# A change to a kernel

A Trainium2 kernel in raw Bass. Each change is traced through the code before it is run; then its result is given, and at the end why.

## The kernel

This version passes the check below.

~~~python
from contextlib import ExitStack
import concourse.bass as bass
from concourse import mybir
from concourse.alu_op_type import AluOpType as ALU
F32 = mybir.dt.float32
F32R = mybir.dt.float32r
I32 = mybir.dt.int32
ACT = mybir.ActivationFunctionType
P = 128
BLOCK = 256
SLOTS = 32
QUAD = 4
BANK = 512
HOT = 11
RAW = 2
DENSE = 2
RING = 3
PIECE = 5
EARLY = 2
COVER = {"cols": 2.0, "zt": 1.0, "h1": 0.2, "h2": 0.15, "y": 0.25}
COVER_STAGE = 2.5
COVER_START = 1.5
TAIL_OVER = 3
def build(nc, dense_t, ids, hot_ids, tables, hot_tables, w1, b1, w2, b2, w3, out):
    nf = len(tables)
    nh = len(hot_tables)
    feats = nf + nh + 1
    batch = dense_t.shape[1]
    blocks = batch // BLOCK
    tiles_block = BLOCK // P
    tiles = blocks * tiles_block
    groups = P // QUAD
    groups_block = BLOCK // QUAD
    pairs = feats * (feats - 1) // 2
    d1, d2 = w1.shape[1], w2.shape[1]
    m1, m2 = d1 // P, d2 // P
    assert batch % BLOCK == 0 and 2 * BLOCK == BANK and 2 * groups_block == P and m1 == 4 and m2 == 2
    chunks = [t.shape[0] // P for t in hot_tables]
    chunk_at = [sum(chunks[:j]) for j in range(nh + 1)]
    row_kinds = sorted(set(chunks))
    turn_groups = [list(range(f, min(f + 4, nf))) for f in range(0, nf, 4)]
    n_turn = len(turn_groups)
    per_fill = BANK // (QUAD * feats)
    n_gram = groups // per_fill
    assert n_gram * per_fill == groups
    gram_block = tiles_block * n_gram
    half_pairs, pair_start = [0, 0], []
    for q in range(feats - 1):
        pair_start.append(half_pairs[q % 2])
        half_pairs[q % 2] += feats - 1 - q
    col_groups = [list(range(q, min(q + 8, feats - 1), 2)) for q in range(0, feats - 1, 8)]
    assert (feats - 1) % 2 == 0
    rest = 64
    z_blocks = [[(0, slice(0, half_pairs[0] - rest))], [(1, slice(0, P))],
                [(1, slice(P - rest, half_pairs[1])), (0, slice(half_pairs[0] - rest, half_pairs[0]))]]
    n_kz = len(z_blocks)
    kz = [blk[0][1].stop - blk[0][1].start for blk in z_blocks]
    assert sum(kz) == pairs and max(kz) <= P
    n_cols = len(col_groups)
    tail = ([("cols", g) for g in range(n_cols)] + [("zt", k) for k in range(n_kz)]
            + [("h1", m) for m in range(m1)] + [("h2", m) for m in range(m2)] + [("y", 0)])
    tail_count = {kind: len([1 for key in tail if key[0] == kind]) for kind in ("cols", "zt", "h1", "h2", "y")}
    tail_bank = {key: j % 2 for j, key in enumerate(tail)}
    tail_nth = {key: j // 2 for j, key in enumerate(tail)}
    tail_per = [len([j for j in range(len(tail)) if j % 2 == b]) for b in range(2)]
    layer = {kind: [(part, "hi", k) for k in range(n) for part in ("hi", "lo")]
             + [("hi", "lo", k) for k in range(n)] for kind, n in (("h1", n_kz), ("h2", m1))}
    layer["h1"].insert(0, ("w", "x", 0))
    parts = {"cols": 1, "zt": 1, "h1": -(-len(layer["h1"]) // 2), "h2": -(-len(layer["h2"]) // 2), "y": 1}
    tail_steps = [(key, part) for key in tail for part in range(parts[key[0]])]
    items = blocks * nh
    pieces, item_end = [], []
    for it in range(items):
        n = chunks[it % nh]
        count = -(-n // PIECE)
        cut = [i * n // count for i in range(count + 1)]
        pieces += [(it, cut[i], cut[i + 1]) for i in range(count)]
        item_end.append(len(pieces))
    item_start = [0] + item_end[:-1]
    def ids_pair_end(pair):
        return item_end[min(2 * pair + 1, items - 1)]
    def hot_steps(first, last):
        steps = []
        for p in range(first, last):
            steps.append(("hot", p))
            for pair in range(1, -(-items // 2)):
                if p == ids_pair_end(pair - 1) - RING:
                    steps.append(("ids", pair))
        return steps
    def plan(h):
        tail_of = [("tail", h - 1, *step) for step in tail_steps] if h > 0 else []
        turns = [[("turn", h * tiles_block + k, g) for g in range(n_turn)] for k in range(tiles_block)]
        first = item_start[h * nh + EARLY]
        last = item_end[h * nh + nh - 1]
        n = last - first
        tail_at = [COVER_START]
        for _, _, key, part in tail_of:
            stage_ends = part == parts[key[0]] - 1 and key[1] == tail_count[key[0]] - 1
            tail_at.append(tail_at[-1] + (COVER_STAGE if stage_ends else COVER[key[0]]))
        scale = (n + TAIL_OVER) / tail_at[-1] if tail_of else 0
        left = [(at * scale, step) for step, at in zip(tail_of, tail_at)]
        ends = [i for i in range(n) if first + i + 1 in item_end]
        turn_at = [ends[(g + 1) * len(ends) // n_turn - 1] for g in range(n_turn)]
        steps = []
        for i in range(n):
            while left and left[0][0] <= i:
                steps.append(left.pop(0)[1])
            steps += hot_steps(first + i, first + i + 1)
            steps += [turn for turn, at in zip(turns[0], turn_at) if at == i]
        m = h * gram_block
        for i in range(n_gram):
            while left and left[0][0] <= n + i:
                steps.append(left.pop(0)[1])
            steps += turns[1][i * n_turn // n_gram:(i + 1) * n_turn // n_gram]
            steps.append(("gram", m + i))
        assert len([s for s in steps if s[0] == "tail"]) == len(tail_of)
        m += n_gram
        a, b = (item_start[(h + 1) * nh], item_end[(h + 1) * nh + EARLY - 1]) if h + 1 < blocks else (0, 0)
        for i in range(n_gram):
            steps.append(("gram", m + i))
            steps += hot_steps(a + i * (b - a) // n_gram, a + (i + 1) * (b - a) // n_gram)
        steps.append(("xt free", h))
        return steps
    first_steps = [("ids", 0)] + hot_steps(0, item_end[EARLY - 1])
    order = first_steps + [step for h in range(blocks) for step in plan(h)]
    fills = [("hot", pieces[s[1]][0]) if s[0] == "hot" else s for s in order
             if s[0] == "turn" or (s[0] == "hot" and s[1] == item_start[pieces[s[1]][0]])]
    fill_no = {step: n for n, step in enumerate(fills)}
    def pieces_made():
        made, nxt, used, pair = [], 0, -1, -1
        for step in order:
            if step[0] == "hot":
                used = step[1]
            elif step[0] == "ids":
                pair = step[1]
            end = min(used + RING + 1, ids_pair_end(pair) if pair >= 0 else 0)
            made.append(list(range(nxt, max(nxt, end))))
            nxt = max(nxt, end)
        assert nxt == len(pieces)
        return made
    with ExitStack() as ctx:
        def sb(name, shape, dt=F32):
            return ctx.enter_context(nc.sbuf_tensor(name, shape, dt))
        def psum(name, shape):
            return ctx.enter_context(nc.psum_tensor(name, shape, F32))
        def sem(name):
            return ctx.enter_context(nc.semaphore(name))
        ident = sb("ident", [P, P])
        ids_sb = sb("ids_sb", [P, tiles, nf], I32)
        raw = [sb(f"raw{k}", [P, nf, P]) for k in range(RAW)]
        xt = sb("xt", [P, BLOCK, SLOTS])
        dense_sb = [sb(f"dense_sb{k}", [P, BLOCK]) for k in range(DENSE)]
        y_sb = sb("y_sb", [1, 2, BLOCK])
        hot_hi = sb("hot_hi", [P, chunk_at[nh], P], F32R)
        hot_lo = sb("hot_lo", [P, chunk_at[nh], P], F32R)
        ids_raw = sb("ids_raw", [P, 2, BLOCK], I32)
        ids_row = sb("ids_row", [P, 2, BLOCK], F32R)
        pick = sb("pick", [P, P], F32R)
        row_no = {n: sb(f"row_no{n}", [P, n]) for n in row_kinds}
        onehot = sb("onehot", [P, RING, PIECE, BLOCK], F32R)
        gram = sb("gram", [P, feats - 1, groups_block])
        z = sb("z", [P, QUAD, half_pairs[0]])
        h1 = sb("h1", [P, m1, BLOCK])
        h2 = sb("h2", [P, m2, BLOCK])
        with nc.sbuf_tensor("table_home", [P, 2 * (n_kz * d1 + m1 * d2 + n_kz * BLOCK + m1 * BLOCK)], F32) as table_home:
            pass
        split_weights = sb("split_weights", [P, 2 * (n_kz * d1 + m1 * d2)], F32R)
        zt_hi = sb("zt_hi", [P, n_kz, BLOCK], F32R)
        zt_lo = sb("zt_lo", [P, n_kz, BLOCK], F32R)
        h1_hi = sb("h1_hi", [P, m1, BLOCK], F32R)
        h1_lo = sb("h1_lo", [P, m1, BLOCK], F32R)
        w1z_hi, w1z_lo, w2_hi, w2_lo = (
            split_weights[:, at:at + n * width].rearrange("p (k n) -> p k n", k=n)
            for at, n, width in ((0, n_kz, d1), (n_kz * d1, n_kz, d1), (2 * n_kz * d1, m1, d2),
                                 (2 * n_kz * d1 + m1 * d2, m1, d2)))
        w1d_sb = sb("w1d_sb", [P, d1])
        w3_sb = sb("w3_sb", [P, m2])
        b1_sb = sb("b1_sb", [P, m1])
        b2_sb = sb("b2_sb", [P, m2])
        flat = [raw[1][:, :, :].rearrange("p a b -> p (a b)"), table_home[:, :],
                h1[:, :, :].rearrange("p m n -> p (m n)"), gram[:, :, :].rearrange("p q g -> p (q g)")]
        homes = [(0, 0)] + [(1, 10 * P * n) for n in range(5)] + [(2, 0), (3, 0)] + [(1, 10 * P * n) for n in (5, 0, 1)]
        homes = homes[:nh]
        hot_in = [flat[b][:, at:at + n * P] for (b, at), n in zip(homes, chunks)]
        home_free = [max([i + 1 for i in range(j) if homes[i] == homes[j]], default=0) for j in range(nh)]
        raw_home, _, h1_home, gram_home = (max([j + 1 for j in range(nh) if homes[j][0] == b], default=0) for b in range(4))
        w1z_in = [h1[:, 0:2, :], h1[:, 2:4, :], h2[:, :, :]]
        w2_in = [z[:, :, :].rearrange("p s c -> p (s c)")[:, 0:2 * d2],
                 h1[:, 0:2, :].rearrange("p m n -> p (m n)")]
        weight_parts = [(w1z_hi[0:n, k, :], w1z_lo[0:n, k, :], w1z_in[k][0:n, :, :].rearrange("p m n -> p (m n)"))
                        for k, n in enumerate(kz)]
        weight_parts += [(*(part[:, 2 * k:2 * k + 2, :].rearrange("p k n -> p (k n)") for part in (w2_hi, w2_lo)), w2_in[k])
                         for k in range(2)]
        n_weights = 8
        x_ps = [psum(f"x_ps{b}", [P, BANK]) for b in range(3)]
        ids_ps = psum("ids_ps", [P, 2, BLOCK])
        gram_ps = [psum(f"gram_ps{b}", [P, BANK]) for b in range(2)]
        tail_ps = [psum(f"tail_ps{b}", [P, BANK]) for b in range(2)]
        ids_in = sem("ids_in")
        rows_in = [[sem(f"rows_in{k}_{g}") for g in range(n_turn)] for k in range(RAW)]
        last_in = [[sem(f"last_in{k}_{g}") for g in range(n_turn)] for k in range(RAW)]
        hot_landed = [sem(f"hot_landed{j}") for j in range(nh)]
        ids_raw_in = [sem(f"ids_raw_in{k}") for k in range(2)]
        ids_raw_cleared = sem("ids_raw_cleared")
        dense_in = [sem(f"dense_in{k}") for k in range(DENSE)]
        weights_in = sem("weights_in")
        rest_weights_in = sem("rest_weights_in")
        weights_rounded = sem("weights_rounded")
        weights_split = sem("weights_split")
        odd_copied = sem("odd_copied")
        even_copied = sem("even_copied")
        rest_turned = sem("rest_turned")
        zt_rounded = sem("zt_rounded")
        zt_split = sem("zt_split")
        h1_rounded = sem("h1_rounded")
        h1_split = sem("h1_split")
        ident_ready = sem("ident_ready")
        consts_ready = sem("consts_ready")
        hot_rounded = sem("hot_rounded")
        hot_split = sem("hot_split")
        ids_row_ready = sem("ids_row_ready")
        pick_ready = sem("pick_ready")
        xt_cleared = sem("xt_cleared")
        ids_full = sem("ids_full")
        piece_ready = sem("piece_ready")
        piece_used = sem("piece_used")
        turn_full = [sem(f"turn_full{k}") for k in range(RAW)]
        x_copied = sem("x_copied")
        dense_copied = sem("dense_copied")
        gram_full = sem("gram_full")
        gram_act = sem("gram_act")
        gram_dve = sem("gram_dve")
        tail_full = {kind: sem(f"{kind}_full") for kind in tail_count}
        tail_copied = [sem(f"tail_copied{b}") for b in range(2)]
        y_copied = sem("y_copied")
        y_stored = [sem(f"y_stored{k}") for k in range(2)]
        block = ctx.enter_context(nc.Block())
        def reach(eng, which, value):
            if value > 0:
                eng.wait_ge(which, value)
        def gram_copy(eng, copy, done, quads, m):
            eng.wait_ge(gram_full, m + 1)
            h, i = divmod(m, gram_block)
            if i == 0:
                reach(eng, tail_full["cols"], h * n_cols)
                if h == 0:
                    reach(eng, hot_split, gram_home)
            for s in quads:
                rows = slice(32 * s, 32 * s + 32)
                src = gram_ps[m % 2][rows, 0:per_fill * QUAD * feats].rearrange(
                    "p (g c) -> p c g", g=per_fill)[:, s * feats:(s + 1) * feats - 1, :]
                last = copy(gram[rows, :, per_fill * i:per_fill * (i + 1)], src)
            last.then_inc(done, 1)
        def pairs_copy(copy, j, odd):
            rows = slice(odd * groups_block, (odd + 1) * groups_block)
            for c, even in enumerate(col_groups[j]):
                q = even + odd
                src = tail_ps[tail_bank["cols", j]][rows, c * P:(c + 1) * P].rearrange(
                    "g (s p) -> g s p", s=QUAD)[:, :, q + 1:feats]
                last = copy(z[rows, :, pair_start[q]:pair_start[q] + feats - 1 - q], src)
            return last
        def tail_copy(act, h, key):
            copy = nc.scalar.copy
            kind, j = key
            bank = tail_bank[key]
            ps = tail_ps[bank]
            act.wait_ge(tail_full[kind], h * tail_count[kind] + j + 1)
            if kind == "cols":
                last = pairs_copy(copy, j, 0)
                if h == blocks - 1:
                    last.then_inc(even_copied, 1)
                    act.wait_ge(even_copied, j + 1)
                    act.wait_ge(odd_copied, j + 1)
                    act.sem_inc(tail_copied[bank], 1)
                    return
                last = pairs_copy(copy, j, 1)
            elif kind == "zt":
                src = ps[0:kz[j], 0:BLOCK].rearrange("p (s g) -> p g s", s=QUAD)
                copy(zt_hi[0:kz[j], j, :].rearrange("p (g s) -> p g s", s=QUAD), src).then_inc(zt_rounded, 1)
                return
            elif kind == "h1":
                bias = b1_sb[:, j:j + 1]
                nc.scalar.activation(h1_hi[:, j, :], ps[:, 0:BLOCK], ACT.Relu, bias=bias).then_inc(h1_rounded, 1)
                last = nc.scalar.activation(h1[:, j, :], ps[:, 0:BLOCK], ACT.Relu, bias=bias)
            elif kind == "h2":
                last = nc.scalar.activation(h2[:, j, :], ps[:, 0:BLOCK], ACT.Relu, bias=b2_sb[:, j:j + 1])
            else:
                reach(act, y_stored[h % 2], 16 * (h // 2))
                copy(y_sb[0:1, h % 2, :], ps[0:1, 0:BLOCK]).then_inc(y_copied, 1)
                act.wait_ge(y_copied, h + 1)
                act.sem_inc(tail_copied[bank], 1)
                return
            last.then_inc(tail_copied[bank], 1)
        def tail_split(dve, h, key):
            kind, j = key
            bank = tail_bank[key]
            if kind == "zt":
                dve.wait_ge(zt_rounded, h * n_kz + j + 1)
                src = tail_ps[bank][0:kz[j], 0:BLOCK].rearrange("p (s g) -> p g s", s=QUAD)
                hi, lo = (part[0:kz[j], j, :].rearrange("p (g s) -> p g s", s=QUAD) for part in (zt_hi, zt_lo))
                nc.vector.tensor_tensor(lo, src, hi.bitcast(F32), ALU.subtract).then_inc(zt_split, 1)
                dve.wait_ge(zt_split, h * n_kz + j + 1)
                dve.sem_inc(tail_copied[bank], 1)
            elif kind == "h1":
                dve.wait_ge(tail_copied[bank], h * tail_per[bank] + tail_nth[key] + 1)
                nc.vector.tensor_tensor(h1_lo[:, j, :], h1[:, j, :], h1_hi[:, j, :].bitcast(F32),
                                        ALU.subtract).then_inc(h1_split, 1)
        @block.sync
        def _(sp):
            def dense_load(h):
                sp.dma_start(dense_sb[h % DENSE][:, :], dense_t[:, h * BLOCK:(h + 1) * BLOCK]).then_inc(
                    dense_in[h % DENSE], 16)
            def ids_load(h):
                sp.dma_start(ids_raw[0:nh, h % 2, :], hot_ids[:, h * BLOCK:(h + 1) * BLOCK]).then_inc(ids_raw_in[h % 2], 16)
            sp.dma_start(ids_sb[:, :, :], ids).then_inc(ids_in, 16)
            sp.wait_ge(ids_raw_cleared, 1)
            for h in range(2):
                ids_load(h)
            for j in range(nh):
                reach(sp, hot_split, home_free[j])
                sp.dma_start(hot_in[j], hot_tables[j].rearrange("(p c) d -> p (c d)", p=P)).then_inc(hot_landed[j], 16)
                if j == EARLY:
                    dense_load(0)
            reach(sp, hot_split, h1_home)
            for k, n in enumerate(kz):
                sp.dma_start(w1z_in[k][0:n, :, :].rearrange("p m n -> p (m n)"),
                             w1[sum(kz[:k]):sum(kz[:k + 1]), :]).then_inc(weights_in, 16)
            sp.dma_start(w1d_sb[:, :], w1[pairs:pairs + P, :]).then_inc(weights_in, 16)
            sp.dma_start(w3_sb[:, :], w3).then_inc(weights_in, 16)
            sp.dma_start(b1_sb[:, :], b1).then_inc(weights_in, 16)
            sp.dma_start(b2_sb[:, :], b2).then_inc(weights_in, 16)
            for k, landed in ((0, weights_in), (1, rest_weights_in)):
                if k == 1:
                    for h in range(1, DENSE):
                        dense_load(h)
                    sp.wait_ge(weights_split, 1)
                sp.dma_start(w2_in[k].rearrange("p (k n) -> p k n", k=2),
                             w2.rearrange("(k p) n -> p k n", p=P)[:, 2 * k:2 * k + 2, :]).then_inc(landed, 16)
            for h in range(blocks):
                if h + 2 < blocks:
                    sp.wait_ge(ids_row_ready, h + 1)
                    ids_load(h + 2)
                if h + DENSE < blocks:
                    sp.wait_ge(tail_full["h1"], (h + 1) * m1)
                    sp.wait_ge(dense_copied, h + 1)
                    dense_load(h + DENSE)
                sp.wait_ge(y_copied, h + 1)
                sp.dma_start(out[:, h * BLOCK:(h + 1) * BLOCK], y_sb[0:1, h % 2, :]).then_inc(y_stored[h % 2], 16)
            for k in range(2):
                sp.wait_ge(y_stored[k], 16 * (blocks // 2))
        @block.gpsimd
        def _(pool):
            nc.gpsimd.memset(ids_raw[:, :, :], 0).then_inc(ids_raw_cleared, 1)
            nc.gpsimd.memset(ident[:, :], 0.0).then_inc(consts_ready, 1)
            pool.wait_ge(consts_ready, 1)
            nc.gpsimd.affine_select(out=ident[:, :], in_=ident[:, :], compare_op=ALU.not_equal, fill=1.0, base=0,
                                    pattern=[[-1, P]], channel_multiplier=1).then_inc(ident_ready, 1)
            for n in row_kinds:
                nc.gpsimd.iota(row_no[n][:, :], pattern=[[1, n]], base=0, channel_multiplier=n,
                               allow_small_or_imprecise_dtypes=True).then_inc(consts_ready, 1)
            pool.wait_ge(ids_in, 16)
            for t in range(tiles):
                k = t % RAW
                if t == 1:
                    reach(pool, hot_split, raw_home)
                for g, fs in enumerate(turn_groups):
                    reach(pool, turn_full[k], (t // RAW - 1) * n_turn + g + 1)
                    if g > 0:
                        pool.wait_ge(rows_in[k][g - 1], (t // RAW + 1) * (16 * (len(turn_groups[g - 1]) - 1)))
                    elif t > 0:
                        pool.wait_ge(rows_in[(t - 1) % RAW][n_turn - 1],
                                     ((t - 1) // RAW + 1) * (16 * (len(turn_groups[n_turn - 1]) - 1)))
                    for f in fs:
                        nc.gpsimd.indirect_dma_start(
                            out=raw[k][:, f, :], out_offset=None, in_=tables[f],
                            in_offset=bass.IndirectOffsetOnAxis(ap=ids_sb[:, t, f:f + 1], axis=0),
                        ).then_inc(last_in[k][g] if f == fs[-1] else rows_in[k][g], 16)
        @block.tensor
        def _(pe):
            def x_free(n):
                reach(pe, x_copied, n - (len(x_ps) - 1) if n > 0 else 0)
                return x_ps[n % len(x_ps)]
            def turn_rows(t, g):
                k = t % RAW
                ps = x_free(fill_no["turn", t, g])
                pe.wait_ge(rows_in[k][g], (t // RAW + 1) * (16 * (len(turn_groups[g]) - 1)))
                pe.wait_ge(last_in[k][g], (t // RAW + 1) * 16)
                for c, f in enumerate(turn_groups[g]):
                    last = nc.tensor.transpose(ps[:, c * P:(c + 1) * P], raw[k][:, f, :], ident[:, :])
                last.then_inc(turn_full[k], 1)
            def hot_ids_spread(pair):
                if pair > 0:
                    pe.wait_ge(piece_ready, ids_pair_end(pair - 1))
                pe.wait_ge(ids_row_ready, min(2 * pair + 1, items - 1) // nh + 1)
                for it in range(2 * pair, min(2 * pair + 2, items)):
                    h, j = divmod(it, nh)
                    last = nc.tensor.matmul(ids_ps[:, it % 2, :], pick[:, j:j + 1].to_broadcast([P, P]),
                                            ids_row[:, h % 2, :], start=True, stop=True)
                last.then_inc(ids_full, 1)
            def hot_piece(p):
                it, a, b = pieces[p]
                j = it % nh
                n = fill_no["hot", it]
                ps = (x_free(n) if a == 0 else x_ps[n % len(x_ps)])[:, 0:BLOCK]
                if it < nh and a == 0:
                    pe.wait_ge(hot_split, j + 1)
                pe.wait_ge(piece_ready, p + 1)
                for c in range(a, b):
                    for table in (hot_hi, hot_lo):
                        last = nc.tensor.matmul(ps, table[:, chunk_at[j] + c, :], onehot[:, p % RING, c - a, :],
                                                start=(c == 0 and table is hot_hi),
                                                stop=(c == chunks[j] - 1 and table is hot_lo))
                last.then_inc(piece_used, 1)
            def products(m):
                h, i = divmod(m, gram_block)
                if i % n_gram == 0:
                    t = h * tiles_block + i // n_gram
                    pe.wait_ge(x_copied, max(fill_no["turn", t, n_turn - 1], fill_no["hot", h * nh + nh - 1]) + 1)
                    pe.wait_ge(dense_copied, h + 1)
                for done in (gram_act, gram_dve):
                    reach(pe, done, m - 1)
                for g in range(per_fill):
                    b = (i * per_fill + g) * QUAD
                    col = g * QUAD * feats
                    last = nc.tensor.matmul(gram_ps[m % 2][:, col:col + QUAD * feats],
                                            xt[:, b:b + QUAD, :].rearrange("p b f -> p (b f)"),
                                            xt[:, b:b + QUAD, 0:feats], start=True, stop=True)
                last.then_inc(gram_full, 1)
            def tail_has(kind, h):
                for b in range(2):
                    nth = [tail_nth[key] for key in tail if key[0] == kind and tail_bank[key] == b]
                    if nth:
                        pe.wait_ge(tail_copied[b], h * tail_per[b] + max(nth) + 1)
            def tail_step(h, key, part):
                kind, j = key
                bank = tail_bank[key]
                ps = tail_ps[bank]
                if part == 0:
                    if j == 0:
                        if kind == "cols":
                            for done in (gram_act, gram_dve):
                                pe.wait_ge(done, (h + 1) * gram_block)
                        elif kind == "zt":
                            tail_has("cols", h)
                    reach(pe, tail_copied[bank], h * tail_per[bank] + tail_nth[key])
                if kind == "cols":
                    for c, q in enumerate(col_groups[j]):
                        last = nc.tensor.transpose(ps[:, c * P:(c + 1) * P],
                                                   gram[:, q:q + 2, :].rearrange("p q g -> p (q g)"), ident[:, :])
                elif kind == "zt":
                    for n, (odd, of) in enumerate(z_blocks[j]):
                        if n > 0:
                            last.then_inc(rest_turned, 1)
                            pe.wait_ge(rest_turned, h + 1)
                        rows = slice(odd * groups_block, (odd + 1) * groups_block)
                        for s in range(QUAD):
                            last = nc.tensor.transpose(
                                ps[0:of.stop - of.start, s * groups_block:(s + 1) * groups_block],
                                z[rows, s, of], ident[rows, rows])
                elif kind in layer:
                    products_of = layer[kind]
                    w = slice(j * P, (j + 1) * P)
                    for n in range(2 * part, min(2 * part + 2, len(products_of))):
                        a, b, k = products_of[n]
                        if j == 0 and a == "hi":
                            if kind == "h1":
                                pe.wait_ge(zt_rounded if b == "hi" else zt_split, h * n_kz + k + 1)
                            else:
                                pe.wait_ge(h1_rounded if b == "hi" else h1_split, h * m1 + k + 1)
                        if b == "x":
                            weights, moving = w1d_sb[:, w], dense_sb[h % DENSE][:, :]
                        elif kind == "h1":
                            weights = {"hi": w1z_hi, "lo": w1z_lo}[a][0:kz[k], k, w]
                            moving = {"hi": zt_hi, "lo": zt_lo}[b][0:kz[k], k, :]
                        else:
                            weights = {"hi": w2_hi, "lo": w2_lo}[a][:, k, w]
                            moving = {"hi": h1_hi, "lo": h1_lo}[b][:, k, :]
                        last = nc.tensor.matmul(ps[:, 0:BLOCK], weights, moving,
                                                start=(n == 0), stop=(n == len(products_of) - 1))
                else:
                    for c in range(m2):
                        h2_bank = tail_bank["h2", c]
                        pe.wait_ge(tail_copied[h2_bank], h * tail_per[h2_bank] + tail_nth["h2", c] + 1)
                        last = nc.tensor.matmul(ps[0:1, 0:BLOCK], w3_sb[:, c:c + 1], h2[:, c, :],
                                                start=(c == 0), stop=(c == m2 - 1))
                if part == parts[kind] - 1:
                    last.then_inc(tail_full[kind], 1)
            pe.wait_ge(ident_ready, 1)
            pe.wait_ge(pick_ready, 1)
            for kind, *what in order:
                if kind == "ids":
                    hot_ids_spread(*what)
                elif kind == "hot":
                    hot_piece(*what)
                elif kind == "turn":
                    turn_rows(*what)
                elif kind == "tail":
                    if what == [0, *tail_steps[0]]:
                        pe.wait_ge(weights_in, n_weights * 16)
                        pe.wait_ge(weights_split, len(weight_parts))
                    tail_step(*what)
                elif kind == "gram":
                    products(*what)
            for step in tail_steps:
                tail_step(blocks - 1, *step)
        @block.scalar
        def _(act):
            copy = nc.scalar.copy
            def hot_round(j):
                act.wait_ge(hot_landed[j], 16)
                copy(hot_hi[:, chunk_at[j]:chunk_at[j + 1], :].rearrange("p c d -> p (c d)"), hot_in[j]).then_inc(
                    hot_rounded, 1)
            def hot_copy(it):
                h, j = divmod(it, nh)
                act.wait_ge(piece_used, item_end[it])
                if it == 0:
                    act.wait_ge(xt_cleared, 1)
                copy(xt[:, :, nf + j], x_ps[fill_no["hot", it] % len(x_ps)][:, 0:BLOCK]).then_inc(x_copied, 1)
                if j == 0:
                    act.wait_ge(dense_in[h % DENSE], (h // DENSE + 1) * 16)
                    copy(xt[:, :, nf + nh], dense_sb[h % DENSE][:, :]).then_inc(dense_copied, 1)
            for j in range(EARLY):
                hot_round(j)
            waiting, next_round = [], EARLY
            for kind, *what in order:
                if kind == "hot":
                    it = pieces[what[0]][0]
                    if what[0] == item_start[it] and next_round < nh:
                        hot_round(next_round)
                        next_round += 1
                    if what[0] + 1 == item_end[it]:
                        if it >= nh and it % nh < EARLY:
                            waiting.append(it)
                        else:
                            hot_copy(it)
                elif kind == "xt free":
                    if waiting:
                        act.wait_ge(gram_full, (what[0] + 1) * gram_block)
                    for it in waiting:
                        hot_copy(it)
                    waiting = []
                    if what[0] == 0:
                        act.wait_ge(weights_in, n_weights * 16)
                        act.wait_ge(hot_split, nh)
                        for n, (hi, _, src) in enumerate(weight_parts):
                            if n == len(weight_parts) - 1:
                                act.wait_ge(rest_weights_in, 16)
                            copy(hi, src).then_inc(weights_rounded, 1)
                elif kind == "turn":
                    t, g = what
                    fs = turn_groups[g]
                    act.wait_ge(turn_full[t % RAW], t // RAW * n_turn + g + 1)
                    b = (t % tiles_block) * P
                    src = x_ps[fill_no["turn", t, g] % len(x_ps)][:, 0:len(fs) * P].rearrange("p (f b) -> p b f", b=P)
                    copy(xt[:, b:b + P, fs[0]:fs[-1] + 1], src).then_inc(x_copied, 1)
                elif kind == "tail":
                    h, key, part = what
                    if part == parts[key[0]] - 1:
                        tail_copy(act, h, key)
                elif kind == "gram":
                    gram_copy(act, copy, gram_act, (0, 1), *what)
            for key in tail:
                tail_copy(act, blocks - 1, key)
        @block.vector
        def _(dve):
            copy = nc.vector.tensor_copy
            def hot_residue(j):
                dve.wait_ge(hot_rounded, j + 1)
                part = slice(chunk_at[j], chunk_at[j + 1])
                nc.vector.tensor_tensor(hot_lo[:, part, :].rearrange("p c d -> p (c d)"), hot_in[j],
                                        hot_hi[:, part, :].rearrange("p c d -> p (c d)").bitcast(F32),
                                        ALU.subtract).then_inc(hot_split, 1)
            def make_piece(p):
                it, a, b = pieces[p]
                if p == item_start[it]:
                    if it < nh:
                        hot_residue(it)
                    dve.wait_ge(ids_full, it // 2 + 1)
                reach(dve, piece_used, p + 1 - RING)
                n = b - a
                nc.vector.tensor_tensor(onehot[:, p % RING, 0:n, :],
                                        ids_ps[:, it % 2, :].unsqueeze(1).to_broadcast([P, n, BLOCK]),
                                        row_no[chunks[it % nh]][:, a:b].unsqueeze(2).to_broadcast([P, n, BLOCK]),
                                        ALU.is_equal).then_inc(piece_ready, 1)
            def ids_round(h):
                dve.wait_ge(ids_raw_in[h % 2], (h // 2 + 1) * 16)
                copy(ids_row[:, h % 2, :], ids_raw[:, h % 2, :]).then_inc(ids_row_ready, 1)
            dve.wait_ge(ids_raw_cleared, 1)
            ids_round(0)
            dve.wait_ge(ident_ready, 1)
            copy(pick[:, :], ident[:, :]).then_inc(pick_ready, 1)
            dve.wait_ge(consts_ready, 1 + len(row_kinds))
            nc.vector.memset(xt[:, :, feats:], 0.0).then_inc(xt_cleared, 1)
            rounded = 1
            for (kind, *what), made in zip(order, pieces_made()):
                if kind == "ids" and rounded <= min(2 * what[0] + 3, items - 1) // nh:
                    ids_round(rounded)
                    rounded += 1
                if kind == "tail":
                    h, key, part = what
                    if part == parts[key[0]] - 1:
                        tail_split(dve, h, key)
                elif kind == "gram":
                    gram_copy(dve, copy, gram_dve, (2, 3), *what)
                elif kind == "xt free" and what[0] == 0:
                    for n, (hi, lo, src) in enumerate(weight_parts):
                        dve.wait_ge(weights_rounded, n + 1)
                        nc.vector.tensor_tensor(lo, src, hi.bitcast(F32), ALU.subtract).then_inc(weights_split, 1)
                for p in made:
                    make_piece(p)
            for key in tail:
                if key[0] == "cols":
                    dve.wait_ge(tail_full["cols"], (blocks - 1) * n_cols + key[1] + 1)
                    pairs_copy(copy, key[1], 1).then_inc(odd_copied, 1)
                tail_split(dve, blocks - 1, key)
def kernel(**inputs):
    import numpy as np
    import concourse.bacc as bacc
    from concourse.bass_utils import run_bass_kernel_spmd
    batch, n_tables = inputs["ids"].shape
    rows = [inputs[f"tbl_{f}"].shape[0] for f in range(n_tables)]
    hot = sorted(range(n_tables), key=lambda f: rows[f])[:HOT]
    cold = [f for f in range(n_tables) if f not in hot]
    order = cold + hot + [n_tables]
    start = [i * (n_tables + 1) - i * (i + 1) // 2 for i in range(n_tables + 1)]
    halves = [[start[min(a, b)] + abs(a - b) - 1 for n, a in list(enumerate(order))[h:-1:2] for b in order[n + 1:]]
              for h in range(2)]
    rest = len(halves[0]) - 64
    pair_rows = halves[0][:rest] + halves[1][:P] + halves[0][rest:] + halves[1][P:]
    w1 = np.asarray(inputs["W_top1"])
    ids = np.asarray(inputs["ids"])
    arrays = {
        "dense_t": inputs["r_dense_x"].T,
        "ids": ids[:, cold].reshape(batch // P, P, len(cold)).transpose(1, 0, 2),
        "hot_ids": ids[:, hot].T,
        "w1": np.concatenate([w1[pair_rows], w1[len(pair_rows):]]),
        "b1": np.asarray(inputs["b_top1"]).reshape(-1, P).T,
        "w2": inputs["W_top2"],
        "b2": np.asarray(inputs["b_top2"]).reshape(-1, P).T,
        "w3": np.asarray(inputs["W_top3"]).reshape(-1, P).T,
    }
    for f in range(n_tables):
        table = np.asarray(inputs[f"tbl_{f}"])
        if f in hot:
            table = np.concatenate([table, np.zeros((-rows[f] % P, table.shape[1]), table.dtype)])
        arrays[f"tbl_{f}"] = table
    arrays = {n: np.ascontiguousarray(a) for n, a in arrays.items()}
    nc = bacc.Bacc("TRN2", target_bir_lowering=False, num_devices=1, dynamic_dma_scratch_size=4096)
    ap = {n: nc.dram_tensor(f"in_{n}", a.shape, mybir.dt.from_np(a.dtype), kind="ExternalInput").ap()
          for n, a in arrays.items()}
    y = nc.dram_tensor("y_out", (1, batch), F32, kind="ExternalOutput").ap()
    build(nc, ap["dense_t"], ap["ids"], ap["hot_ids"], [ap[f"tbl_{f}"] for f in cold], [ap[f"tbl_{f}"] for f in hot],
          ap["w1"], ap["b1"], ap["w2"], ap["b2"], ap["w3"], y)
    r = run_bass_kernel_spmd(nc, [{f"in_{n}": a for n, a in arrays.items()}], core_ids=[0])
    return r.results[0]["y_out"].reshape(batch, 1)
~~~

## The check

Each version is built for the chip and then run in the instruction-level simulator with its race detector on. The run must end, and the outputs must be finite and agree with the reference within bounds. A version can fail by a data race, a semaphore race, a deadlock, NaN or inf, wrong values, a read of memory that it has not written, or a refusal by the build. The simulator fills memory that was never written with NaN and refuses most reads of bytes that still belong to an earlier tile.

## Change 1, to the kernel above

~~~diff
--- before.py
+++ after.py
@@ -17,6 +17,7 @@
 RING = 3
 PIECE = 5
 EARLY = 2
+BURST = 3
 COVER = {"cols": 2.0, "zt": 1.0, "h1": 0.2, "h2": 0.15, "y": 0.25}
 COVER_STAGE = 2.5
 COVER_START = 1.5
@@ -68,6 +69,15 @@
     layer["h1"].insert(0, ("w", "x", 0))
     parts = {"cols": 1, "zt": 1, "h1": -(-len(layer["h1"]) // 2), "h2": -(-len(layer["h2"]) // 2), "y": 1}
     tail_steps = [(key, part) for key in tail for part in range(parts[key[0]])]
+    assert RAW * nf % BURST == 0
+    def is_last(t, f):
+        return (t * nf + f) % BURST == BURST - 1
+    def lead_count(t, g, upto=None):
+        fs = turn_groups[g]
+        full = len([f for f in fs if not is_last(t, f)])
+        return t // RAW * full + len([f for f in fs if not is_last(t, f) and (upto is None or f <= upto)])
+    def last_count(t, g):
+        return (t // RAW + 1) * len([f for f in turn_groups[g] if is_last(t, f)])
     items = blocks * nh
     pieces, item_end = [], []
     for it in range(items):
@@ -82,10 +92,8 @@
     def hot_steps(first, last):
         steps = []
         for p in range(first, last):
+            steps += [("ids", pair) for pair in range(2, -(-items // 2)) if p == ids_pair_end(pair - 2)]
             steps.append(("hot", p))
-            for pair in range(1, -(-items // 2)):
-                if p == ids_pair_end(pair - 1) - RING:
-                    steps.append(("ids", pair))
         return steps
     def plan(h):
         tail_of = [("tail", h - 1, *step) for step in tail_steps] if h > 0 else []
@@ -121,7 +129,7 @@
             steps += hot_steps(a + i * (b - a) // n_gram, a + (i + 1) * (b - a) // n_gram)
         steps.append(("xt free", h))
         return steps
-    first_steps = [("ids", 0)] + hot_steps(0, item_end[EARLY - 1])
+    first_steps = [("ids", 0), ("ids", 1)] + hot_steps(0, item_end[EARLY - 1])
     order = first_steps + [step for h in range(blocks) for step in plan(h)]
     fills = [("hot", pieces[s[1]][0]) if s[0] == "hot" else s for s in order
              if s[0] == "turn" or (s[0] == "hot" and s[1] == item_start[pieces[s[1]][0]])]
@@ -150,11 +158,12 @@
         raw = [sb(f"raw{k}", [P, nf, P]) for k in range(RAW)]
         xt = sb("xt", [P, BLOCK, SLOTS])
         dense_sb = [sb(f"dense_sb{k}", [P, BLOCK]) for k in range(DENSE)]
-        y_sb = sb("y_sb", [1, 2, BLOCK])
+        y_sb = sb("y_sb", [1, BLOCK])
         hot_hi = sb("hot_hi", [P, chunk_at[nh], P], F32R)
         hot_lo = sb("hot_lo", [P, chunk_at[nh], P], F32R)
-        ids_raw = sb("ids_raw", [P, 2, BLOCK], I32)
+        ids_raw = sb("ids_raw", [P, BLOCK], I32)
         ids_row = sb("ids_row", [P, 2, BLOCK], F32R)
+        ids_wide = sb("ids_wide", [P, 2, 2, BLOCK])
         pick = sb("pick", [P, P], F32R)
         row_no = {n: sb(f"row_no{n}", [P, n]) for n in row_kinds}
         onehot = sb("onehot", [P, RING, PIECE, BLOCK], F32R)
@@ -197,10 +206,10 @@
         gram_ps = [psum(f"gram_ps{b}", [P, BANK]) for b in range(2)]
         tail_ps = [psum(f"tail_ps{b}", [P, BANK]) for b in range(2)]
         ids_in = sem("ids_in")
-        rows_in = [[sem(f"rows_in{k}_{g}") for g in range(n_turn)] for k in range(RAW)]
+        lead_in = [[sem(f"lead_in{k}_{g}") for g in range(n_turn)] for k in range(RAW)]
         last_in = [[sem(f"last_in{k}_{g}") for g in range(n_turn)] for k in range(RAW)]
         hot_landed = [sem(f"hot_landed{j}") for j in range(nh)]
-        ids_raw_in = [sem(f"ids_raw_in{k}") for k in range(2)]
+        ids_raw_in = sem("ids_raw_in")
         ids_raw_cleared = sem("ids_raw_cleared")
         dense_in = [sem(f"dense_in{k}") for k in range(DENSE)]
         weights_in = sem("weights_in")
@@ -222,6 +231,7 @@
         pick_ready = sem("pick_ready")
         xt_cleared = sem("xt_cleared")
         ids_full = sem("ids_full")
+        ids_copied = sem("ids_copied")
         piece_ready = sem("piece_ready")
         piece_used = sem("piece_used")
         turn_full = [sem(f"turn_full{k}") for k in range(RAW)]
@@ -233,7 +243,7 @@
         tail_full = {kind: sem(f"{kind}_full") for kind in tail_count}
         tail_copied = [sem(f"tail_copied{b}") for b in range(2)]
         y_copied = sem("y_copied")
-        y_stored = [sem(f"y_stored{k}") for k in range(2)]
+        y_stored = sem("y_stored")
         block = ctx.enter_context(nc.Block())
         def reach(eng, which, value):
             if value > 0:
@@ -285,8 +295,8 @@
             elif kind == "h2":
                 last = nc.scalar.activation(h2[:, j, :], ps[:, 0:BLOCK], ACT.Relu, bias=b2_sb[:, j:j + 1])
             else:
-                reach(act, y_stored[h % 2], 16 * (h // 2))
-                copy(y_sb[0:1, h % 2, :], ps[0:1, 0:BLOCK]).then_inc(y_copied, 1)
+                reach(act, y_stored, 16 * h)
+                copy(y_sb[:, :], ps[0:1, 0:BLOCK]).then_inc(y_copied, 1)
                 act.wait_ge(y_copied, h + 1)
                 act.sem_inc(tail_copied[bank], 1)
                 return
@@ -311,16 +321,17 @@
                 sp.dma_start(dense_sb[h % DENSE][:, :], dense_t[:, h * BLOCK:(h + 1) * BLOCK]).then_inc(
                     dense_in[h % DENSE], 16)
             def ids_load(h):
-                sp.dma_start(ids_raw[0:nh, h % 2, :], hot_ids[:, h * BLOCK:(h + 1) * BLOCK]).then_inc(ids_raw_in[h % 2], 16)
+                sp.dma_start(ids_raw[0:nh, :], hot_ids[:, h * BLOCK:(h + 1) * BLOCK]).then_inc(ids_raw_in, 16)
             sp.dma_start(ids_sb[:, :, :], ids).then_inc(ids_in, 16)
             sp.wait_ge(ids_raw_cleared, 1)
-            for h in range(2):
-                ids_load(h)
+            ids_load(0)
             for j in range(nh):
                 reach(sp, hot_split, home_free[j])
                 sp.dma_start(hot_in[j], hot_tables[j].rearrange("(p c) d -> p (c d)", p=P)).then_inc(hot_landed[j], 16)
                 if j == EARLY:
                     dense_load(0)
+                    sp.wait_ge(ids_row_ready, 1)
+                    ids_load(1)
             reach(sp, hot_split, h1_home)
             for k, n in enumerate(kz):
                 sp.dma_start(w1z_in[k][0:n, :, :].rearrange("p m n -> p (m n)"),
@@ -337,20 +348,19 @@
                 sp.dma_start(w2_in[k].rearrange("p (k n) -> p k n", k=2),
                              w2.rearrange("(k p) n -> p k n", p=P)[:, 2 * k:2 * k + 2, :]).then_inc(landed, 16)
             for h in range(blocks):
-                if h + 2 < blocks:
+                if h > 0 and h + 1 < blocks:
                     sp.wait_ge(ids_row_ready, h + 1)
-                    ids_load(h + 2)
+                    ids_load(h + 1)
                 if h + DENSE < blocks:
                     sp.wait_ge(tail_full["h1"], (h + 1) * m1)
                     sp.wait_ge(dense_copied, h + 1)
                     dense_load(h + DENSE)
                 sp.wait_ge(y_copied, h + 1)
-                sp.dma_start(out[:, h * BLOCK:(h + 1) * BLOCK], y_sb[0:1, h % 2, :]).then_inc(y_stored[h % 2], 16)
-            for k in range(2):
-                sp.wait_ge(y_stored[k], 16 * (blocks // 2))
+                sp.dma_start(out[:, h * BLOCK:(h + 1) * BLOCK], y_sb[:, :]).then_inc(y_stored, 16)
+            sp.wait_ge(y_stored, 16 * blocks)
         @block.gpsimd
         def _(pool):
-            nc.gpsimd.memset(ids_raw[:, :, :], 0).then_inc(ids_raw_cleared, 1)
+            nc.gpsimd.memset(ids_raw[:, :], 0).then_inc(ids_raw_cleared, 1)
             nc.gpsimd.memset(ident[:, :], 0.0).then_inc(consts_ready, 1)
             pool.wait_ge(consts_ready, 1)
             nc.gpsimd.affine_select(out=ident[:, :], in_=ident[:, :], compare_op=ALU.not_equal, fill=1.0, base=0,
@@ -365,16 +375,16 @@
                     reach(pool, hot_split, raw_home)
                 for g, fs in enumerate(turn_groups):
                     reach(pool, turn_full[k], (t // RAW - 1) * n_turn + g + 1)
-                    if g > 0:
-                        pool.wait_ge(rows_in[k][g - 1], (t // RAW + 1) * (16 * (len(turn_groups[g - 1]) - 1)))
-                    elif t > 0:
-                        pool.wait_ge(rows_in[(t - 1) % RAW][n_turn - 1],
-                                     ((t - 1) // RAW + 1) * (16 * (len(turn_groups[n_turn - 1]) - 1)))
                     for f in fs:
+                        n = t * nf + f
+                        if n % BURST == 0:
+                            for lead in range(max(n - BURST, 0), n - 1):
+                                tl, fl = divmod(lead, nf)
+                                pool.wait_ge(lead_in[tl % RAW][fl // 4], 16 * lead_count(tl, fl // 4, fl))
                         nc.gpsimd.indirect_dma_start(
                             out=raw[k][:, f, :], out_offset=None, in_=tables[f],
                             in_offset=bass.IndirectOffsetOnAxis(ap=ids_sb[:, t, f:f + 1], axis=0),
-                        ).then_inc(last_in[k][g] if f == fs[-1] else rows_in[k][g], 16)
+                        ).then_inc(last_in[k][g] if is_last(t, f) else lead_in[k][g], 16)
         @block.tensor
         def _(pe):
             def x_free(n):
@@ -383,14 +393,13 @@
             def turn_rows(t, g):
                 k = t % RAW
                 ps = x_free(fill_no["turn", t, g])
-                pe.wait_ge(rows_in[k][g], (t // RAW + 1) * (16 * (len(turn_groups[g]) - 1)))
-                pe.wait_ge(last_in[k][g], (t // RAW + 1) * 16)
+                pe.wait_ge(lead_in[k][g], 16 * lead_count(t, g))
+                reach(pe, last_in[k][g], 16 * last_count(t, g))
                 for c, f in enumerate(turn_groups[g]):
                     last = nc.tensor.transpose(ps[:, c * P:(c + 1) * P], raw[k][:, f, :], ident[:, :])
                 last.then_inc(turn_full[k], 1)
             def hot_ids_spread(pair):
-                if pair > 0:
-                    pe.wait_ge(piece_ready, ids_pair_end(pair - 1))
+                reach(pe, ids_copied, pair)
                 pe.wait_ge(ids_row_ready, min(2 * pair + 1, items - 1) // nh + 1)
                 for it in range(2 * pair, min(2 * pair + 2, items)):
                     h, j = divmod(it, nh)
@@ -519,6 +528,11 @@
                 if j == 0:
                     act.wait_ge(dense_in[h % DENSE], (h // DENSE + 1) * 16)
                     copy(xt[:, :, nf + nh], dense_sb[h % DENSE][:, :]).then_inc(dense_copied, 1)
+            def ids_copy(pair):
+                act.wait_ge(ids_full, pair + 1)
+                if pair > 1:
+                    act.wait_ge(piece_ready, ids_pair_end(pair - 2))
+                copy(ids_wide[:, pair % 2, :, :], ids_ps[:, :, :]).then_inc(ids_copied, 1)
             for j in range(EARLY):
                 hot_round(j)
             waiting, next_round = [], EARLY
@@ -533,6 +547,8 @@
                             waiting.append(it)
                         else:
                             hot_copy(it)
+                elif kind == "ids":
+                    ids_copy(*what)
                 elif kind == "xt free":
                     if waiting:
                         act.wait_ge(gram_full, (what[0] + 1) * gram_block)
@@ -575,16 +591,16 @@
                 if p == item_start[it]:
                     if it < nh:
                         hot_residue(it)
-                    dve.wait_ge(ids_full, it // 2 + 1)
+                    dve.wait_ge(ids_copied, it // 2 + 1)
                 reach(dve, piece_used, p + 1 - RING)
                 n = b - a
                 nc.vector.tensor_tensor(onehot[:, p % RING, 0:n, :],
-                                        ids_ps[:, it % 2, :].unsqueeze(1).to_broadcast([P, n, BLOCK]),
+                                        ids_wide[:, it // 2 % 2, it % 2, :].unsqueeze(1).to_broadcast([P, n, BLOCK]),
                                         row_no[chunks[it % nh]][:, a:b].unsqueeze(2).to_broadcast([P, n, BLOCK]),
                                         ALU.is_equal).then_inc(piece_ready, 1)
             def ids_round(h):
-                dve.wait_ge(ids_raw_in[h % 2], (h // 2 + 1) * 16)
-                copy(ids_row[:, h % 2, :], ids_raw[:, h % 2, :]).then_inc(ids_row_ready, 1)
+                dve.wait_ge(ids_raw_in, (h + 1) * 16)
+                copy(ids_row[:, h % 2, :], ids_raw[:, :]).then_inc(ids_row_ready, 1)
             dve.wait_ge(ids_raw_cleared, 1)
             ids_round(0)
             dve.wait_ge(ident_ready, 1)
@@ -645,7 +661,7 @@
             table = np.concatenate([table, np.zeros((-rows[f] % P, table.shape[1]), table.dtype)])
         arrays[f"tbl_{f}"] = table
     arrays = {n: np.ascontiguousarray(a) for n, a in arrays.items()}
-    nc = bacc.Bacc("TRN2", target_bir_lowering=False, num_devices=1, dynamic_dma_scratch_size=4096)
+    nc = bacc.Bacc("TRN2", target_bir_lowering=False, num_devices=1, dynamic_dma_scratch_size=2048)
     ap = {n: nc.dram_tensor(f"in_{n}", a.shape, mybir.dt.from_np(a.dtype), kind="ExternalInput").ap()
           for n, a in arrays.items()}
     y = nc.dram_tensor("y_out", (1, batch), F32, kind="ExternalOutput").ap()
~~~

### Trace

1. Hunks in order.
 - `BURST = 3`, `is_last`, `lead_count`, `last_count`: new grouping of the gather DMAs.
 - `hot_steps`, `first_steps`: ("ids", pair) moves to just before the first piece of pair-1; pairs 0 and 1 open the order.
 - `y_sb` and `ids_raw` shrink to one slot; `ids_wide` [P,2,2,256] is new.
 - Semaphores: `lead_in` replaces `rows_in`; `ids_raw_in` and `y_stored` become single; `ids_copied` is new.
 - ACT y copy, SP loads, the SP block loop, the final store wait, the Pool memset and the Pool waits are rewritten.
 - PE `turn_rows` and `hot_ids_spread` change waits; ACT gains `ids_copy`; DVE `make_piece` reads `ids_wide`; `ids_round` uses the single slot.
 - DMA scratch goes from 4096 to 2048.

2. Sizes. The inputs are not printed. If nf = 15 then feats = 27, which fits `(feats - 1) % 2 == 0`, four turn groups (the last of 3), `per_fill` = 512 // 108 = 4 and `n_gram` = 8. nh = 11 is fixed by `HOT`. `blocks` is batch // 256, also not printed; the loop guards `h + 2 < blocks` and `h + DENSE < blocks` are meaningful only for at least 3 blocks.

3. Space per partition. `ids_wide` adds 4 x 256 x 4 = 4096 bytes. `y_sb` gives back 1024 and `ids_raw` 1024. The scratch gives back 2048 if it counts bytes per partition. The net is 0, so the SBUF total does not grow on that reading. Semaphores: two removed, one added.

4. `ids_ps` and `ids_wide`. ACT reads one PSUM bank (2 x 256 fp32 = 2 KiB) and writes fp32 SBUF, legal for ScalarE. Can PE overwrite the bank during the read? `reach(pe, ids_copied, pair)` demands all copies up to pair-1. Can ACT overwrite a slot still being read? For pair 2 it waits `piece_ready >= ids_pair_end(0)`, so every piece of pair 0 is finished. DVE waits `ids_copied >= it // 2 + 1` before reading. Both directions are ordered, and DVE no longer touches that bank.

5. Start-up. PE issues spread(0), then needs `ids_copied` 1 for spread(1). ACT has done hot_round(0) and (1), then ids_copy(0), which needs only `ids_full` 1. ids_copy(1) has no piece wait. DVE makes pieces 0 to 2 after `ids_copied` 1. If a third item appears among those pieces, its `hot_rounded` 3 comes from ACT's hot_round(2) at the first hot step, which needs only a table load. The start moves.

6. Steady spread. For pair p, ACT waits for all pieces of pair p-2. The step sits after the last hot step of pair p-2 in `order`, so PE's uses of those pieces precede it and DVE's ring can advance. That introduces no cycle.

7. `ids_raw`. Load 0 comes after the memset. Load 1 waits `ids_row_ready` 1, so block 0 was read. DVE waits 16, 32, 48 on one semaphore, but only one load is ever in flight, so these counts are unambiguous. `y_sb` likewise: ACT waits `y_stored >= 16 * h`, all earlier stores.

8. When does load 2 get issued? SP loop: at h=0 the `h > 0` test fails, so no ids load. With `h + DENSE < blocks`, SP waits `tail_full["h1"] >= 4` and `dense_copied`, loads dense 2, then `sp.wait_ge(y_copied, 1)`. Only at h=1 does it run `ids_load(2)`. The old loop issued `ids_load(2)` at h=0, ahead of these waits. So load 2 now follows the y copy of block 0.

9. When is load 2 needed? DVE calls `ids_round(2)` at the first ids step with `min(2*w + 3, items - 1) // 11 >= 2`, which for items >= 33 means w = 10 (23 // 11 = 2). By the new `hot_steps`, ("ids", 10) stands before piece `ids_pair_end(8)` = `item_end[17]`, the first piece of item 18, block 1, j = 7. There DVE waits `ids_raw_in >= 48`.

10. Where is y of block 0 in `order`? It is a tail step in plan(1). `tail_at` sums to 1.5 + 8.5 (4 cols) + 4.5 (3 zt) + 6.3 (20 h1 steps) + 4.15 (12 h2 steps) + 2.5 = 27.45, and y stands at 24.95. The scale is (n + 3) / 27.45, so y falls at about 0.91 (n + 3). The loop covers items 13 to 21, and tables are sorted by rows, so chunk counts ascend with j: item 18 is the sixth of nine and starts at or before roughly 5/9 of n. So y, and the last h1 step (ending near 0.67 (n + 3)), come after ("ids", 10).

11. Can PE and ACT reach y while DVE stands in `ids_round(2)`? At that step `used` is the last piece of item 17, and DVE has made at most RING = 3 pieces beyond it. PE's `hot_piece` waits `piece_ready >= p + 1`, so it stops a few pieces into item 18 or 19. The tail also needs DVE's `tail_split`: h1 needs `zt_split`, and h2 needs `h1_split`. The h1 splits lie after ("ids", 10) in DVE's order. So `y_copied` stays 0.

12. The cycle: DVE waits for `ids_load(2)`; SP waits for `y_copied` 1 (indeed first for `tail_full["h1"]` 4); ACT's y copy waits for PE's y product; PE waits for DVE. No other line issues `ids_load(2)`. This holds on every schedule with three or more blocks.

13. Pool waits. At n=3 the loop waits `lead_in[0][0] >= 16` and then `>= 32`, with f=0 and f=1 both in flight on that semaphore. Is this a semaphore race? The Trainium skill's DMA page says that two DMAs in flight sharing one semaphore can meet an intermediate count together. The 16 wait is redundant, since 32 follows at once and covers both. At n=9 the waits are 32 then 48, the same shape. It is a possible finding of the detector, but nothing reads data on the strength of the partial count.

14. PE's row waits are totals: g0 waits 48 leads and 16 last; g2 waits 32 leads and 32 last (f 8 and 11). The next RAW round is gated by `turn_full`, so those totals are unambiguous. Whether 2048 bytes of scratch holds a burst of three plus one last is not decided by the printed lines.

15. Weighing. The hang of steps 8 to 12 is certain once blocks >= 3; the partial count of step 13 is met earlier, but only perhaps judged a race. The forecast is a deadlock, with DVE held in `ids_round(2)`.

Verdict before the run: it deadlocks (chance of passing: 7 in 100).

### Result

The version failed with a semaphore race.

~~~text
SemaphoreRace: Pool (I-151) waits for semaphore $101 lead_in0_0 >= 16, which can be met by Pool (I-143) (incremented it to 16) and also by Pool (I-146) (incremented it to 32): on hardware the wait may pass after either.
~~~

## Trying a fix

Step 13 found it: at n=3 Pool's wait `lead_in0_0 >= 16` (I-151) can be met by either gather of f=0 (I-143) or f=1 (I-146). The repair waits once per semaphore, for the burst's total. Steps 8 to 12 hold too, so `ids_load(2)` moves ahead of y's wait.

~~~diff
--- before.py
+++ after.py
@@ -349,7 +349,7 @@
                              w2.rearrange("(k p) n -> p k n", p=P)[:, 2 * k:2 * k + 2, :]).then_inc(landed, 16)
             for h in range(blocks):
-                if h > 0 and h + 1 < blocks:
-                    sp.wait_ge(ids_row_ready, h + 1)
-                    ids_load(h + 1)
+                if h + 2 < blocks:
+                    sp.wait_ge(ids_row_ready, h + 2)
+                    ids_load(h + 2)
                 if h + DENSE < blocks:
                     sp.wait_ge(tail_full["h1"], (h + 1) * m1)
@@ -379,7 +379,10 @@
                         n = t * nf + f
                         if n % BURST == 0:
+                            landed = {}
                             for lead in range(max(n - BURST, 0), n - 1):
                                 tl, fl = divmod(lead, nf)
-                                pool.wait_ge(lead_in[tl % RAW][fl // 4], 16 * lead_count(tl, fl // 4, fl))
+                                landed[tl % RAW, fl // 4] = 16 * lead_count(tl, fl // 4, fl)
+                            for (kl, gl), count in landed.items():
+                                pool.wait_ge(lead_in[kl][gl], count)
                         nc.gpsimd.indirect_dma_start(
                             out=raw[k][:, f, :], out_offset=None, in_=tables[f],
~~~

Each remaining `lead_in` wait counts every lead issued so far on that semaphore, so no partial count is left; leads in two groups still get two waits. `ids_load(h + 2)` waits for `ids_round(h + 1)`, whose load went out one iteration earlier, so the single `ids_raw` slot is free and block 2 no longer needs y of block 0. The risks are a fault hidden behind the race, such as the halved DMA scratch; the counts favour a pass. Chance of passing: 80 in 100.

The patched version passed the check.

The run confirms that the patched program ends without a reported race; it was not run on a chip. The Pool hunk drops a redundant wait and leaves the point where Pool goes on unchanged, so that hunk only quiets the check. Its waits are for each semaphore's running total, not "for the burst's total": at n=9 the wait is for 48, while that burst's two leads add 32. The `ids_load` hunk mends the traced hang, though no run tested it alone. Nothing of the change is given up. The forecast's "whose load went out one iteration earlier" fails at h=0: `ids_load(1)` is issued before the block loop.

## Why change 1 failed

The deciding rule is the one that the message applies: an increment that a wait did not count, but that can meet it in place of one that it counted, races when it is ordered neither after the wait nor after the increments that the wait counted. At the wait for 16, the increments of f=0 and f=1 are both pending and unordered, so either can meet it; a wait for 32 counts both. The kernel before the change put up to three leads on one semaphore but waited only for their full sum.

The order of SP's queue has a rule of its own: a load must not stand behind a wait whose fulfilment needs that load. The kernel before the change issued `ids_load(2)` at h=0, ahead of the wait for `y_copied` 1; change 1 moved it to h=1, behind that wait.

On a chip the reported wait appears harmless. The wait for 32 follows before any gather is issued, and only 32 can have been posted, so it needs both full completions. The Trainium skill's warning that DMAs sharing a semaphore make intermediate counts ambiguous applies to the 16 wait, but nothing acts on that wait alone.

The trace in hindsight. Step 13 found the exact pair, then discounted it: "The 16 wait is redundant, since 32 follows at once". That argument concerns harm on a chip; the check fails a version for a semaphore race, whether or not data depends on the wait. Two leads in flight and a wait for the smaller count were enough to decide.

Step 15 then ranked the hang as certain and the race as "only perhaps judged a race". The race sits at the fourth gather, long before block 1.

The hang of steps 8 to 12 recounts correctly for at least three blocks and nf = 15. It is likely real but was never seen in a run: the race stopped the failing version first, and the patched version mends both at once.

To carry over. When DMAs are throttled by waits for each lead's cumulative count, check whether two leads on the same semaphore can be in flight when the lower count is awaited. A later wait for the full sum may make that harmless on a chip, but the checker still reports the lower wait.
